# Attention block with top-k and linear heads, slot updates, experts

A Trainium2 kernel in raw Bass, and a series of changes to it. Each change is traced through the code, then its result is given.

The attention part walks 64 pairs g = 4m + q, each holding two 128-row score tiles of one head. TensorE forms the scores, ScalarE copies them to `S`, and VectorE takes the top 8 of each of 16 chunks and derives the cut `thr[q]`. ScalarE's `compare` checks the cut, VectorE's `settle` redoes tiles with flagged rows, ScalarE takes exponentials, GpSimd masks them (VectorE for the last two pairs), and TensorE transposes and weighs them. ScalarE's slot g runs `compare` for pair g - 1, `turned_out` for g - 4, `scores_out` for g + 1, `q_mask` for g + 2 and `exponentials` for g - 2. Most buffers rotate over two or four pairs, and counting semaphores order the engines.

## The inputs

The reference program's inputs, by name, type and shape:

~~~text
x: float32 [2, 512, 128]
ctx_1024: float32 [2, 32, 128]
L0_attn_Wqkv: float32 [384, 128]
L0_attn_bqkv: float32 [384]
L0_attn_q_gamma: float32 [8]
L0_attn_q_beta: float32 [8]
L0_attn_k_gamma: float32 [8]
L0_attn_k_beta: float32 [8]
L0_attn_alpha: float32 [16]
L0_attn_Wproj: float32 [128, 128]
L0_attn_bproj: float32 [128]
L0_xattn_Wq: float32 [128, 128]
L0_xattn_Wk: float32 [128, 128]
L0_xattn_Wv: float32 [128, 128]
L0_xattn_gru_wih: float32 [384, 128]
L0_xattn_gru_whh: float32 [384, 128]
L0_xattn_gru_bih: float32 [384]
L0_xattn_gru_bhh: float32 [384]
L0_xattn_slot_norm_w: float32 [128]
L0_xattn_input_norm_w: float32 [128]
L0_ffn_W_A: float32 [8, 64, 128]
L0_ffn_W_B: float32 [8, 256, 64]
L0_ffn_W_up: float32 [8, 256, 128]
L0_ffn_W_down: float32 [8, 128, 256]
~~~

## The kernel

This version passes the check below. Parts that the changes do not touch are left out, as marked.

~~~python
import concourse.bass as bass
from concourse import mybir
from contextlib import ExitStack
F32 = mybir.dt.float32
U32 = mybir.dt.uint32
ALU = mybir.AluOpType
ACT = mybir.ActivationFunctionType
AX = mybir.AxisListType
B, N, C = 2, 512, 128
H = 16
D = C // H
DV = D + 1
M = 32
EXPERTS, RANK, FF = 8, 64, 256
ITERS = 3
P = 128
TPB = N // P
T = B * TPB
TOPK = max(1, int(N * 0.05))
BH = B * H
LN_EPS, RMS_EPS, ATT_EPS, LIN_EPS = 1e-5, 1e-6, 1e-8, 1e-6
SCALE = C ** -0.5
WIDE = P
REMOVED = -3.0e38
CHUNKS = 16
CHUNK = N // CHUNKS
GROUPS = (["wqkv", "xn0", "xn1", "rows", "bproj", "cols", "proj", "wk_wv", "ctx", "kproj", "qk_fold", "vproj", "wih",
# ... lines 28 to 30 left out
def upto(name):
    return GROUPS.index(name) + 1
def build(nc, x, ctx_in, Wqkv, bqkv, q_gamma, q_beta, k_gamma, k_beta, alpha, Wproj, bproj, Wq, Wk, Wv,
          wih, whh, bih, bhh, slot_w, input_w, W_A, W_B, W_up, W_down, out):
    ctx = ExitStack()
    with ctx:
        def sb(name, shape, dt=F32):
            return ctx.enter_context(nc.sbuf_tensor(name, shape, dt))
        def sem(name):
            return ctx.enter_context(nc.semaphore(name))
# ... lines 41 to 49 left out
        ROW = 3 * C + 4 * D + H
# ... lines 51 to 87 left out
        GR = TPB * 2 * H
# ... lines 89 to 97 left out
        S = [S_all[:, i, :] for i in range(TPB)] + [diff[:, i // 2, (i % 2) * N:(i % 2 + 1) * N] for i in range(TPB)]
        W_all, PT_all = sb("W_all", [P, 2, N]), sb("PT_all", [P, 2, N])
        W = [W_all[:, i, :] for i in range(2)]
        E = [E_all[:, i, :] for i in range(TPB)]
        PT = [PT_all[:, i, :] for i in range(2)]
        lead = [sb(f"lead{i}", [P, 2, CHUNKS, 8]) for i in range(2)]
        upper = [sb(f"upper{i}", [P, 2, 32]) for i in range(2)]
        lower = [sb(f"lower{i}", [P, 2, 9]) for i in range(2)]
        rest = sb("rest", [P, 2, CHUNKS * 3])
# ... lines 107 to 112 left out
        top = sb("top", [P, 32])
        negmax = [sb(f"negmax{i}", [P, 2]) for i in range(4)]
        keep = [sb(f"keep{i}", [P, N], mybir.dt.bfloat16) for i in range(2)]
        zb = sb("zb", [P, 8])
# ... lines 117 to 161 left out
        bank = [ctx.enter_context(nc.psum_tensor(f"bank{i}", [P, 512], F32)) for i in range(4)]
        obank = ctx.enter_context(nc.psum_tensor("obank", [P, 3 * 512], F32))
        flagbank = ctx.enter_context(nc.psum_tensor("flagbank", [P, 512], F32))
        def ob(i):
            return obank[:, i * 512:(i + 1) * 512] if i < 3 else flagbank[:, :]
        def o_at(t):
            return (t // 3) * 512 + (t % 3) * H * DV
        def work(b, i):
            return bank[2 * b + i][:, :] if i < 2 else ob((0, 3, 1, 2)[2 * b + i - 2])
        def gate_bank(b, c):
            return (ob(1), ob(3), bank[0][:, :], bank[1][:, :])[c] if b == 0 else bank[c][:, :]
        RANKED = (2, 5)
        PAIRS = BH * TPB // 2
        def pair(m, q):
            m, q = m + q // 4, q % 4
            if isinstance(m, int) and not 0 <= 4 * m + q < PAIRS:
                return None
            return m, q
        def g_of(pr):
            return 4 * pr[0] + pr[1]
        def head_of(pr):
            h = 2 * pr[0] + pr[1] // 2
            return (h // H, h % H) if isinstance(h, int) else ((h >> 4) & 1, h & (H - 1))
        names = """
            x0_in x1_in wqkv_in rows_in cols_in_s ctx_in_s xw_in ffa_in ffb_in ffu_in ffd_in out_s
            consts small act_c fence dchain pchain achain
            stat_s mv_s veps_s rstd_s xn_s xb_s
            group_ps moved
            qkv_ps qk_sb v_sb dsub dsq dvar gstd_s qk_ready fmax_s fexp fready
            csum_s cpow_s pn_s pnw_s
            qm_ready scores_ps scores_sb lead_s topk_step negmax_s thr_s balance_s missed_s flag_ps flags_s redo cut_s
            exp_done z_saved keep_s masked pt_ps pt_sb av_done
            kv_ps kv_sb kv_own ol_ps o_ready ot_ps ot_sb pr_ps
# ... lines 195 to 230 left out
        def _(pool):
            n = [0]
            def link(ins):
                n[0] += 1
                ins.then_inc(s["pchain"], 1)
                pool.wait_ge(s["pchain"], n[0])
# ... lines 237 to 247 left out
            link(nc.gpsimd.affine_select(out=halves[:, 1:2], in_=halves[:, 1:2], compare_op=ALU.is_ge, fill=0.0,
                                         base=-RANK, pattern=[[0, 1]], channel_multiplier=1))
            pool.sem_inc(s["consts"], 1)
            def power(dst, src, width, what):
                const = (minus_half if what < 0 else plus_half)[0:src.shape[0], 0:1]
                return nc.gpsimd.tensor_tensor(dst, src, const.to_broadcast([src.shape[0], width]), ALU.pow)
# ... lines 254 to 266 left out
            def mask(pr):
                g, q = g_of(pr), pr[1]
                pool.wait_ge(s["cut_s"], g + 1)
                pool.sem_inc(s["fence"], 1)
                for w in range(2):
                    if pair(pr[0], pr[1] - 1) is not None:
                        pool.wait_ge(s["masked"], 2 * g + w - 1)
                        pool.sem_inc(s["fence"], 1)
                    nc.gpsimd.tensor_scalar(keep[w][:, :], S[2 * q + w], thr[q][:, w:w + 1], None,
                                            ALU.is_ge).then_inc(s["keep_s"], 1)
                for w in range(2):
                    e = E[(2 * q + w) % 4]
                    pool.wait_ge(s["exp_done"], 2 * g + w + 1)
                    pool.sem_inc(s["fence"], 1)
                    pool.wait_ge(s["keep_s"], 2 * g + w + 1)
                    nc.gpsimd.tensor_tensor(e, e, keep[w][:, :], ALU.mult).then_inc(s["masked"], 1)
# ... lines 283 to 286 left out
            for q in range(4):
                mask((0, q))
            with pool.Fori(1, PAIRS // 4 - 1) as m:
                for q in range(4):
                    mask((m, q))
            for q in range(2):
                mask((PAIRS // 4 - 1, q))
            def lns(k):
                for b in range(B):
                    pool.wait_ge(s["ln_e"], 2 * k + b + 1)
                    power(rstd1[:, b * TPB:(b + 1) * TPB], veps1[:, b * TPB:(b + 1) * TPB], TPB, -1).then_inc(s["ln_r"], 1)
# ... lines 298 to 308 left out
        def _(pe):
            g = [0]
            def group():
                if g[0] >= 2:
                    pe.wait_ge(s["moved"], g[0] - 1)
                g[0] += 1
                return bank[2 + (g[0] - 1) % 2]
            def transposes(srcs, rows=P):
                bk = group()
                for i, src in enumerate(srcs):
                    last = nc.tensor.transpose(bk[0:src.shape[1], i * rows:(i + 1) * rows], src, ident[0:rows, 0:rows])
                last.then_inc(s["group_ps"], 1)
# ... lines 321 to 333 left out
            def qkv(b):
                pe.wait_ge(s["moved"], upto(f"xn{b}"))
                for j in range(TPB):
                    t = b * TPB + j
                    if t >= 2:
                        pe.wait_ge(s["qk_sb"], t - 1)
                        pe.wait_ge(s["v_sb"], t - 1)
                    nc.tensor.matmul(bank[t % 2][:, 0:3 * C], xnT[:, t * P:(t + 1) * P], wqkvT[:, :],
                                     start=True, stop=True).then_inc(s["qkv_ps"], 1)
            def turned_qk(b):
                pe.wait_ge(s["qk_ready"], b + 1)
                for i in range(2):
                    transposes([qk[:, TPB * b + j, i * C:(i + 1) * C] for j in range(TPB)])
# ... lines 347 to 374 left out
            def scores(pr):
                (b, _), g = head_of(pr), g_of(pr)
                pe.wait_ge(s["qm_ready"], g + 1)
                for w in range(2):
                    if pair(pr[0], pr[1] - 1) is not None:
                        pe.wait_ge(s["scores_sb"], 2 * g + w - 1)
                    nc.tensor.matmul(bank[w][:, :], qm[pr[1] % 2][:, w * P:(w + 1) * P], kT[:, bass.ds(b * N, N)],
                                     start=True, stop=True).then_inc(s["scores_ps"], 1)
            def count_missed(pr):
                q = pr[1]
                if q % 2 == 0:
                    return
                pe.wait_ge(s["missed_s"], 2 * pr[0] + q // 2 + 1)
                if pair(pr[0], q - 2) is not None:
                    pe.wait_ge(s["flags_s"], 2 * pr[0] + q // 2)
                nc.tensor.matmul(flagbank[0:1, 0:4], ones_col[:, :], missed[:, :], start=True, stop=True)
                for i in range(4):
                    last = nc.tensor.matmul(flagbank[0:1, 4:5], ones_col[:, :], missed[:, i:i + 1], start=(i == 0), stop=(i == 3))
                last.then_inc(s["flag_ps"], 1)
            def turn(pr):
                g, q = g_of(pr), pr[1]
                for w in range(2):
                    pe.wait_ge(s["masked"], 2 * g + w + 1)
                    pe.wait_ge(s["pt_sb"], 2 * g + w + 1)
                    for c in range(TPB):
                        last = nc.tensor.transpose(bank[2 + w][:, c * P:(c + 1) * P],
                                                   E[(2 * q + w) % 4][:, c * P:(c + 1) * P], ident[:, :])
                    last.then_inc(s["pt_ps"], 1)
# ... lines 403 to 414 left out
            def slot(m, q):
                for step, ahead in ((turn, -4), (scores, 1), (count_missed, -1), (weigh, -4)):
                    pr = pair(m, q + ahead)
                    if pr is not None:
                        step(pr)
            def down_weights(k):
                transposes([wdn_sb[:, 2 * k + i // 2, (i % 2) * P:(i % 2 + 1) * P] for i in range(4)])
# ... lines 422 to 445 left out
            pe.wait_ge(s["kv_sb"], B)
            with pe.Fori(1, PAIRS // 4 - 1) as m:
                for q in range(4):
                    slot(m, q)
            def linear(b):
                for j in range(TPB):
                    last = nc.tensor.matmul(work(b, j // 2)[:, (j % 2) * H * DV:(j % 2 + 1) * H * DV],
                                            qfT[:, (TPB * b + j) * P:(TPB * b + j + 1) * P], kvb[:, b, :],
                                            start=True, stop=True)
                last.then_inc(s["ol_ps"], 1)
            end = PAIRS // 4 - 1
            for q in range(4):
                slot(end, q)
# ... lines 459 to 480 left out
            def layer_norm(k):
                for b in range(B):
                    pe.wait_ge(s["ln_n"], TPB * (2 * k + b + 1))
                    for j in range(TPB):
                        last = nc.tensor.transpose(work(b, 0)[:, j * P:(j + 1) * P], xn[:, b * TPB + j, :], ident[:, :])
                    last.then_inc(s["ln_t"], 1)
# ... lines 487 to 501 left out
                def slots_part(b, bk, i):
                    return nc.tensor.matmul(work(b, bk), whhT[:, i, :], slots[:, b, :], start=True, stop=(bk == 0))
                def turned_scores(b):
                    pe.wait_ge(s["sct_s"], 2 * it + b + 1)
                    for j in range(TPB):
                        last = nc.tensor.transpose(work(b, 0)[0:M, j * P:(j + 1) * P], sct[:, b, j, :], ident[:, :])
                    last.then_inc(s["sc_t"], 1)
                def token_sums(b):
                    pe.wait_ge(s["srec_s"], 2 * it + b + 1)
                    pe.wait_ge(s["ex_s"], 2 * it + b + 1)
                    for j in range(TPB):
                        last = nc.tensor.matmul(work(b, 1)[:, j * WIDE:(j + 1) * WIDE], ex[:, b, j * P:(j + 1) * P],
                                                srec[:, b:b + 1].to_broadcast([M, WIDE]), start=True, stop=True)
                    last.then_inc(s["den_ps"], 1)
                def spread_inverse(b):
                    pe.wait_ge(s["drc_s"], 2 * it + b + 1)
                    for j in range(TPB):
                        last = nc.tensor.matmul(work(b, 1)[0:M, j * P:(j + 1) * P], drc[:, b, j:j + 1].to_broadcast([P, M]),
                                                ident[:, :], start=True, stop=True)
                    last.then_inc(s["rb_ps"], 1)
# ... lines 522 to 544 left out
            def gates(b):
                pe.wait_ge(s["ln_h"], 2 + (b + 1))
                for c in range(4):
                    if b == 1 and c < 2:
                        pe.wait_ge(s["gh_s"], c + 3)
                    if b == 1 and c == 2:
                        pe.wait_ge(s["ln_h"], 4)
                    nc.tensor.matmul(gate_bank(b, c), waT[:, c, :], hT[:, b, :], start=True, stop=True).then_inc(s["ga_ps"], 1)
            def squared_scores(b):
                pe.wait_ge(s["gh_s"], 7 + b)
                for j in range(TPB):
                    for c in range(4):
                        pe.wait_ge(s["sqg_s"], 4 * b + c + 1)
                        last = nc.tensor.matmul(bank[2 + b][:, j * WIDE:(j + 1) * WIDE],
                                                sqg[b][:, c, j * P:(j + 1) * P], blk[:, c, :], start=(c == 0), stop=(c == 3))
                last.then_inc(s["sc_ps"], 1)
# ... lines 561 to 595 left out
        def _(act):
            act.dma_start(wqkv[:, :, :], Wqkv.rearrange("(g p) c -> p g c", p=P)).then_inc(s["wqkv_in"], 16)
            g = [0]
            def copy(dst, src):
                return nc.scalar.activation(dst, src, ACT.Copy)
            def move(name, dst, rows, width):
                assert GROUPS[g[0]] == name
                act.wait_ge(s["group_ps"], g[0] + 1)
                copy(dst, bank[2 + g[0] % 2][0:rows, 0:width]).then_inc(s["moved"], 1)
                g[0] += 1
# ... lines 606 to 613 left out
            act.wait_ge(s["moved"], upto("rows"))
            nc.scalar.activation(alpha_t[:, :], rowb[:, ROW - H:ROW], ACT.Tanh, scale=0.5).then_inc(s["act_c"], 1)
            def squares(b):
                act.wait_ge(s["dsub"], b + 1)
                nc.scalar.activation(sqd[:, b], diff[:, b], ACT.Square).then_inc(s["dsq"], 1)
            def exps(b):
                act.wait_ge(s["fmax_s"], b + 1)
                nc.scalar.activation(sqd[:, b], diff[:, b], ACT.Exp).then_inc(s["fexp"], 1)
            squares(0)
            squares(1)
            for b in range(B):
                act.wait_ge(s["dvar"], b + 1)
                nc.scalar.activation(gstd[:, b], gveps[:, b], ACT.Sqrt).then_inc(s["gstd_s"], 1)
            move("proj", wprojT[:, :], P, C)
            move("wk_wv", wkvT[:, :, :].rearrange("p a b -> p (a b)"), P, 2 * C)
            move("ctx", pnT[:, :], P, B * M)
            move("kproj", kpT[:, :], P, B * M)
            move("qk_fold", fold[:, :], P, B * M)
            move("vproj", vT[:, :], P, B * M)
            move("wih", wihT[:, :, :].rearrange("p a b -> p (a b)"), P, 3 * C)
            for b in range(B):
                move(f"values{b}", gv[:, b, :], M, 3 * C)
            move("whh", whhT[:, :, :].rearrange("p a b -> p (a b)"), P, 3 * C)
            move("wa", waT[:, :, :].rearrange("p a b -> p (a b)"), P, N)
            for k in range(2):
                move(f"wb{k}", wbT[:, 2 * k:2 * k + 2].rearrange("p a f b -> p (a f b)"), P, N)
            def moved_qk(b):
                move(f"qT{b}", qT[:, b * N:(b + 1) * N], P, N)
                move(f"kT{b}", kT[:, b * N:(b + 1) * N], P, N)
            moved_qk(0)
            exps(0)
            for k in range(4):
                if k == 2:
                    exps(1)
                move(f"wup{k}", wupT[:, 4 * k:4 * k + 4, :].rearrange("p a b -> p (a b)"), P, N)
            moved_qk(1)
            def down_weights(k):
                move(f"wdn{k}", wdnT[:, 2 * k:2 * k + 2].rearrange("p a f b -> p (a f b)"), P, N)
            def q_mask(pr):
                (b, h), g, p = head_of(pr), g_of(pr), pr[1] % 2
                if pair(pr[0], pr[1] - 2) is not None:
                    act.wait_ge(s["scores_ps"], 2 * g - 2)
                act.sem_inc(s["fence"], 1)
                nc.scalar.activation(qm[p][:, :], qT[:, bass.ds(b * N + p * 2 * P, 2 * P)], ACT.Copy,
                                     scale=headmask[:, bass.ds(h, 1)]).then_inc(s["qm_ready"], 1)
            def scores_out(pr):
                g, q = g_of(pr), pr[1]
                for w in range(2):
                    act.wait_ge(s["scores_ps"], 2 * g + w + 1)
                    if pair(pr[0], q - 4) is not None:
                        act.wait_ge(s["masked"], 2 * g + w - 7)
                    nc.scalar.activation(S[2 * q + w], bank[w][:, :], ACT.Copy, scale=float(D) ** -0.5
                                         ).then_inc(s["scores_sb"], 1)
            def compare(pr):
                g, q = g_of(pr), pr[1]
                act.wait_ge(s["thr_s"], g + 1)
                act.sem_inc(s["fence"], 1)
                for w in range(2):
                    if w or pair(pr[0], q - 1) is not None:
                        act.wait_ge(s["balance_s"], 2 * g + w)
                    nc.scalar.activation(signs[:, :], S[2 * q + w], ACT.Sign, bias=thr[q][:, w:w + 1], scale=-1.0,
                                         accum_out=balance[:, 2 * (q % 2) + w:2 * (q % 2) + w + 1]).then_inc(s["balance_s"], 1)
            def exponentials(pr):
                g, q = g_of(pr), pr[1]
                act.wait_ge(s["negmax_s"], g + 1)
                if pair(pr[0], q - 2) is not None:
                    act.wait_ge(s["pt_ps"], 2 * g - 2)
                if q == 0 and pair(pr[0], q - 1) is not None:
                    act.wait_ge(s["z_saved"], pr[0])
                for w in range(2):
                    nc.scalar.activation(E[(2 * q + w) % 4], S[2 * q + w], ACT.Exp, bias=negmax[q][:, w:w + 1],
                                         accum_out=zb[:, 2 * q + w:2 * q + w + 1]).then_inc(s["exp_done"], 1)
                if q == 3:
                    act.wait_ge(s["exp_done"], 2 * g + 2)
                    act.sem_inc(s["fence"], 1)
                    copy(zall[:, bass.ds(pr[0], 1), :], zb[:, :].rearrange("p (o j) -> p o j", o=1)).then_inc(s["z_saved"], 1)
            def turned_out(pr):
                g = g_of(pr)
                for w in range(2):
                    act.wait_ge(s["pt_ps"], 2 * g + w + 1)
                    act.wait_ge(s["av_done"], 2 * g + w + 1)
                    copy(PT[w], bank[2 + w][:, :]).then_inc(s["pt_sb"], 1)
            def slot(m, q):
                first = [(compare, -1), (turned_out, -4)]
                if q % 2:
                    first.reverse()
                for step, ahead in (*first, (scores_out, 1), (q_mask, 2), (exponentials, -2)):
                    pr = pair(m, q + ahead)
                    if pr is not None:
                        step(pr)
            act.sem_inc(s["pt_sb"], 2)
            act.sem_inc(s["av_done"], 2)
            for q in range(-3, 0):
                slot(0, q)
            down_weights(0)
            down_weights(1)
            slot(0, 0)
            down_weights(2)
            down_weights(3)
            move("qf0", qfT[:, 0:N], P, N)
            move("qf1", qfT[:, N:2 * N], P, N)
            slot(0, 1)
            for b in range(B):
                act.wait_ge(s["kv_ps"], b + 1)
                copy(kvb[:, b, :], bank[2 + b][:, 0:H * DV]).then_inc(s["kv_sb"], 1)
            for q in range(2, 4):
                slot(0, q)
            with act.Fori(1, PAIRS // 4 - 1) as m:
                for q in range(4):
                    slot(m, q)
            for q in range(8):
                slot(PAIRS // 4 - 1, q)
            for b in range(B):
                act.wait_ge(s["ot_ps"], b + 1)
                copy(oT[:, b, :], work(b, 0)).then_inc(s["ot_sb"], 1)
            def layer_norm(k, dst):
                for b in range(B):
                    act.wait_ge(s["ln_t"], 2 * k + b + 1)
                    copy(dst[:, b, :], work(b, 0)).then_inc(s["ln_h"], 1)
            layer_norm(0, slots)
            def slot_squares(it, b):
                if it == 0:
                    act.wait_ge(s["ln_h"], b + 1)
                elif it < ITERS:
                    act.wait_ge(s["slot_s"], 2 * (it - 1) + b + 1)
                    act.wait_ge(s["ms_ps"], 2 * (it - 1) + b + 1)
                else:
                    return
                nc.scalar.activation(sqT[:, b, :], slots[:, b, :], ACT.Square).then_inc(s["sl_sq"], 1)
            slot_squares(0, 0)
            slot_squares(0, 1)
            for it in range(ITERS):
                for b in range(B):
                    act.wait_ge(s["ms_ps"], 2 * it + b + 1)
                    if it:
                        act.wait_ge(s["rn_s"], 2 * (it - 1) + b + 1)
                    nc.scalar.activation(mse[:, b, :], work(b, 0)[:, 0:TPB * WIDE:WIDE], ACT.Copy, bias=RMS_EPS).then_inc(s["ms_sb"], 1)
                for b in range(B):
                    act.wait_ge(s["snm_s"], 2 * it + b + 1)
                    if it:
                        act.wait_ge(s["at_s"], 2 * (it - 1) + b + 1)
                    nc.scalar.activation(ex[:, b, :], work(b, 0)[0:M, :], ACT.Exp, bias=snm[:, b:b + 1], scale=SCALE,
                                         accum_out=ssum[:, b:b + 1]).then_inc(s["ex_s"], 1)
                for b in range(B):
                    act.wait_ge(s["hn_ps"], 2 * it + b + 1)
                    nc.scalar.activation(hw[:, b, :], work(b, 0), ACT.Identity, bias=half_hn[:, :], scale=0.5).then_inc(s["hw_s"], 1)
                for b in range(B):
                    act.wait_ge(s["g_ps"], 3 * (2 * it + b) + 1)
                    nc.scalar.activation(rt[:, b, :], work(b, 2), ACT.Tanh, bias=half_rz[:, 0:1], scale=0.5).then_inc(s["rt_s"], 1)
                    act.wait_ge(s["g_ps"], 3 * (2 * it + b) + 3)
                    nc.scalar.activation(zt[:, b, :], work(b, 3), ACT.Tanh, bias=half_rz[:, 1:2], scale=0.5).then_inc(s["zt_s"], 1)
                    if b == 1:
                        slot_squares(it + 1, 0)
# ... lines 767 to 770 left out
            def gates_out(b):
                for c in range(4):
                    act.wait_ge(s["ga_ps"], 4 * b + c + 1)
                    copy(gh[b][:, c, :], gate_bank(b, c)).then_inc(s["gh_s"], 1)
            def gate_tanh(k):
                for f in range(2):
                    kk = 2 * k + f
                    act.wait_ge(s["gu_ps"], kk + 1)
                    if k:
                        act.wait_ge(s["a2_s"], kk - 1)
                    nc.scalar.activation(th[f][:, :], ob(f), ACT.Tanh, scale=0.5).then_inc(s["th_s"], 1)
            gates_out(0)
            gate_tanh(0)
# ... lines 784 to 791 left out
        def _(dve):
            v = nc.vector
            n = [0]
            def link(ins):
                n[0] += 1
                ins.then_inc(s["dchain"], 1)
                dve.wait_ge(s["dchain"], n[0])
# ... lines 799 to 808 left out
            link(v.memset(ones_row[:, :], 1.0))
            dve.sem_inc(s["small"], 1)
            for b in range(B):
                dve.wait_ge(s[f"x{b}_in"], 16)
# ... lines 813 to 847 left out
            def groups(ap):
                return ap.rearrange("p (g d) -> p g d", d=D)
            def each(ap):
                return ap.rearrange("p (g o) -> p g o", o=1).to_broadcast([P, GR, D])
            def qk_flat(b):
                return qk[:, TPB * b:TPB * (b + 1), :].rearrange("p t c -> p (t c)")
# ... lines 854 to 863 left out
                v.tensor_tensor(groups(diff[:, b]), groups(qk_flat(b)), each(gmean[:, b]), ALU.subtract).then_inc(s["dsub"], 1)
            for b in range(B):
                dve.wait_ge(s["dsq"], b + 1)
                link(v.tensor_reduce(gvar[:, b], groups(sqd[:, b]), op=ALU.add, axis=AX.X))
                v.tensor_scalar(gveps[:, b], gvar[:, b], 1.0 / D, LN_EPS, ALU.mult, ALU.add).then_inc(s["dvar"], 1)
            both = lambda a: a[:, :, :].rearrange("p b g -> p (b g)")
            dve.wait_ge(s["gstd_s"], 2)
            link(v.reciprocal(both(grough), both(gstd)))
            link(v.tensor_tensor(both(gprod), both(grough), both(gveps), ALU.mult))
            link(v.scalar_tensor_tensor(out=both(gfix), in0=both(grough), scalar=-0.5, in1=both(gprod), op0=ALU.mult, op1=ALU.mult))
            link(v.scalar_tensor_tensor(out=both(grstd), in0=both(gfix), scalar=1.5, in1=both(grough), op0=ALU.add, op1=ALU.mult))
            dve.wait_ge(s["moved"], upto("ctx"))
            v.tensor_scalar(pnTw[:, :], pnT[:, :], cols[:, 1:2], None, ALU.mult).then_inc(s["pnw_s"], 1)
            for b in range(B):
                dve.wait_ge(s["dsub"], b + 1)
                link(v.tensor_tensor(groups(qk_flat(b)), groups(diff[:, b]), each(grstd[:, b]), ALU.mult))
                x3 = qk[:, TPB * b:TPB * (b + 1), :]
                for last, table, op in ((False, gammab, ALU.mult), (True, betab, ALU.add)):
                    tb = table[:, :, :, :].rearrange("p (o a) h d -> p o (a h d)", o=1).to_broadcast([P, TPB, 2 * C])
                    ins = v.tensor_tensor(x3, x3, tb, op)
                    if last:
                        ins.then_inc(s["qk_ready"], 1)
                    else:
                        link(ins)
            for b in range(B):
                dve.wait_ge(s["qk_ready"], b + 1)
                link(v.tensor_reduce(gmax[:, b], groups(qk_flat(b)), op=ALU.max, axis=AX.X))
                v.tensor_tensor(groups(diff[:, b]), groups(qk_flat(b)), each(gmax[:, b]), ALU.subtract).then_inc(s["fmax_s"], 1)
            for b in range(B):
                dve.wait_ge(s["fexp"], b + 1)
                link(v.tensor_reduce(gden[:, b], groups(sqd[:, b]), op=ALU.add, axis=AX.X))
                link(v.reciprocal(grec[:, b], gden[:, b]))
                v.tensor_tensor(groups(feat[:, TPB * b:TPB * (b + 1), :].rearrange("p t c -> p (t c)")), groups(sqd[:, b]),
                                each(grec[:, b]), ALU.mult).then_inc(s["fready"], 1)
            dve.wait_ge(s["moved"], upto("qk_fold"))
            for i in range(P // (B * M)):
                ins = v.tensor_scalar(foldw[:, i, :], fold[:, :], cols[:, 0:1], None, ALU.mult)
            link(ins)
            steps = [0]
            def step(ins):
                ins.then_inc(s["topk_step"], 1)
                steps[0] += 1
                return steps[0]
            def after(k):
                if k:
                    dve.wait_ge(s["topk_step"], k)
            def leader(pr, w, c):
                g, q = g_of(pr), pr[1]
                if c == 0:
                    dve.wait_ge(s["scores_sb"], 2 * g + w + 1)
                    dve.sem_inc(s["fence"], 1)
                ins = v.max(lead[q % 2][:, w, c, :], S[2 * q + w][:, c * CHUNK:(c + 1) * CHUNK])
                if c == CHUNKS - 1:
                    ins.then_inc(s["lead_s"], 1)
            def first_round(pr, w):
                g, z = g_of(pr), pr[1] % 2
                dve.wait_ge(s["lead_s"], 2 * g + w + 1)
                dve.sem_inc(s["fence"], 1)
                k = step(v.max(upper[z][:, w, 0:8], lead[z][:, w, :, 0:3]))
                step(v.max(lower[z][:, w, 1:9], lead[z][:, w, :, 3:8]))
                return k
            def threshold(pr, first):
                q, z = pr[1], pr[1] % 2
                up = upper[z]
                done = [first, first_round(pr, 1)]
                for r in range(3):
                    for w in range(2):
                        src = lead[z][:, w, :, 0:3] if r == 0 else rest[:, w, :]
                        dst = rest[:, w, :].rearrange("p (c k) -> p c k", k=3) if r == 0 else rest[:, w, :]
                        after(done[w])
                        done[w] = step(v.match_replace(dst, up[:, w, 8 * r:8 * r + 8], src, REMOVED))
                    if r == 0:
                        v.tensor_scalar(negmax[q][:, :], up[:, :, 0], -1.0, None, ALU.mult).then_inc(s["negmax_s"], 1)
                    for w in range(2):
                        after(done[w])
                        done[w] = step(v.max(up[:, w, 8 * r + 8:8 * r + 16], rest[:, w, :]))
                return done[1]
            def merge(pr, part, k):
                q, z = pr[1], pr[1] % 2
                after(k)
                if part == 0:
                    return step(v.tensor_tensor(cand[:, :, :], upper[z][:, :, TOPK - 1:TOPK - 10:-1], lower[z][:, :, :], ALU.min))
                v.tensor_reduce(thr[q][:, :], cand[:, :, :], op=ALU.max, axis=AX.X).then_inc(s["thr_s"], 1)
                return 0
            def find_missed(pr):
                dve.wait_ge(s["balance_s"], 2 * g_of(pr) + 2)
                dve.sem_inc(s["fence"], 1)
                v.tensor_scalar(missed[:, :], balance[:, :], float(N - 1 - 2 * (TOPK - 1)), None,
                                ALU.is_lt).then_inc(s["missed_s"], 1)
            def whole_row(pr, w):
                row_ = S[2 * pr[1] + w]
                k = 0
                for r in range(4):
                    if k:
                        dve.wait_ge(s["redo"], k)
                    v.max(top[:, 8 * r:8 * r + 8], row_ if r == 0 else W[0]).then_inc(s["redo"], 1)
                    k += 1
                    if r < 3:
                        dve.wait_ge(s["redo"], k)
                        v.match_replace(W[0], top[:, 8 * r:8 * r + 8], row_ if r == 0 else W[0], REMOVED).then_inc(s["redo"], 1)
                        k += 1
                dve.wait_ge(s["redo"], k)
                v.tensor_copy(thr[pr[1]][:, w:w + 1], top[:, TOPK - 1:TOPK]).then_inc(s["redo"], 1)
                dve.wait_ge(s["redo"], k + 1)
                dve.sem_clear(s["redo"])
            def settle(first, second):
                dve.wait_ge(s["flags_s"], 2 * first[0] + first[1] // 2 + 1)
                dve.sem_inc(s["fence"], 1)
                with dve.If(dve.value_load(flags[0:1, 4:5], min_val=0, max_val=4 * P)):
                    for i in range(4):
                        with dve.If(dve.value_load(flags[0:1, i:i + 1], min_val=0, max_val=P)):
                            whole_row((first, second)[i // 2], i % 2)
                dve.sem_inc(s["cut_s"], 2)
            MERGE, FIND, READ = (0, 2), 4, 9
            def first_leaders(pr, last, found):
                for c in range(CHUNKS):
                    if pr is not None:
                        leader(pr, 0, c)
                    if last is not None and c in MERGE:
                        found = merge(last, MERGE.index(c), found)
            def second_leaders(pr, last):
                for c in range(CHUNKS):
                    if pr is not None:
                        leader(pr, 1, c)
                    if last is not None and last[1] % 2 and c == FIND:
                        find_missed(last)
                    if last is not None and last[1] % 2 and c == READ:
                        dve.wait_ge(s["flag_ps"], 2 * last[0] + last[1] // 2 + 1)
                        v.tensor_copy(flags[:, :], flagbank[0:1, 0:5]).then_inc(s["flags_s"], 1)
            def turn(m):
                for q in range(4):
                    second_leaders((m, q), pair(m, q - 1))
                    first = first_round((m, q), 0)
                    if q % 2 == 0 and pair(m, q - 2) is not None:
                        settle(pair(m, q - 2), pair(m, q - 1))
                    found = threshold((m, q), first)
                    first_leaders(pair(m, q + 1), (m, q), found)
                dve.wait_ge(s["topk_step"], steps[0])
                dve.sem_clear(s["topk_step"])
                steps[0] = 0
            last = (PAIRS // 4 - 1, 3)
            first_leaders((0, 0), None, 0)
            turn(0)
            with dve.Fori(1, PAIRS // 4 - 1) as m:
                turn(m)
            turn(PAIRS // 4 - 1)
            second_leaders(None, last)
            settle((PAIRS // 4 - 1, 2), last)
            dve.wait_ge(s["masked"], 2 * PAIRS - 4)
            for q in range(2, 4):
                for w in range(2):
                    dve.wait_ge(s["exp_done"], 2 * (PAIRS - 4 + q) + w + 1)
                    e = E[(2 * q + w) % 4]
                    v.scalar_tensor_tensor(out=e, in0=S[2 * q + w], scalar=thr[q][:, w:w + 1], in1=e,
                                           op0=ALU.is_ge, op1=ALU.mult).then_inc(s["masked"], 1)
            def share(b, a, j0, j1):
                products = []
                for j in range(j0, j1):
                    if a == 0:
                        src = obank[:, o_at(TPB * b + j):o_at(TPB * b + j) + H * DV].rearrange("p (h e) -> p h e", e=DV)
                        z = zall[:, b * H // 2:(b + 1) * H // 2, :].rearrange("p m (i j) -> p (m i) j", j=TPB)[:, :, j]
                        ins = v.scalar_tensor_tensor(out=den[:, b, a, j, :], in0=z, scalar=ATT_EPS, in1=src[:, :, D],
                                                     op0=ALU.mult, op1=ALU.add)
                    else:
                        src = work(b, j // 2)[:, (j % 2) * H * DV:(j % 2 + 1) * H * DV].rearrange("p (h e) -> p h e", e=DV)
                        ins = v.tensor_scalar(den[:, b, a, j, :], src[:, :, D], LIN_EPS, None, ALU.add)
                    products.append(src)
                link(ins)
                link(v.reciprocal(rden[:, b, a, j0:j1].rearrange("p j h -> p (j h)"), den[:, b, a, j0:j1].rearrange("p j h -> p (j h)")))
                link(v.tensor_tensor(wden[:, b, a, j0:j1], rden[:, b, a, j0:j1],
                                     mix[:, a, :].rearrange("p (o h) -> p o h", o=1).to_broadcast([P, j1 - j0, H]), ALU.mult))
                for j, src in zip(range(j0, j1), products):
                    ins = v.tensor_tensor((o_s, o_l)[a][:, b, j, :].rearrange("p (h d) -> p h d", d=D), src[:, :, 0:D],
                                          wden[:, b, a, j, :].rearrange("p (h o) -> p h o", o=1).to_broadcast([P, H, D]), ALU.mult)
                link(ins)
            def mixed(b):
                v.tensor_tensor(o_tok[:, b], o_s[:, b], o_l[:, b], ALU.add).then_inc(s["o_ready"], 1)
            dve.wait_ge(s["ol_ps"], 1)
            share(0, 1, 0, TPB)
            dve.wait_ge(s["av_done"], BH * TPB // 2 + 2)
            dve.wait_ge(s["z_saved"], BH // 4)
            share(0, 0, 0, TPB - 1)
            dve.wait_ge(s["av_done"], BH * TPB + 2)
            share(0, 0, TPB - 1, TPB)
            mixed(0)
            dve.wait_ge(s["z_saved"], BH // 2)
            share(1, 0, 0, TPB)
            dve.wait_ge(s["ol_ps"], 2)
            share(1, 1, 0, TPB)
            mixed(1)
            def layer_norm(k, added, new, old):
                for b in range(B):
                    dve.wait_ge(s[added], b + 1)
                    flat = "p j c -> p (j c)"
                    link(v.tensor_tensor(new[:, b].rearrange(flat), work(b, 1), old[:, b].rearrange(flat), ALU.add))
                    for j in range(TPB):
                        ins = v.bn_stats(stats[:, b * TPB + j, :], new[:, b, j, :])
                    link(ins)
                    for j in range(TPB):
                        ins = v.bn_aggr(mv[:, b * TPB + j, :], stats[:, b * TPB + j, :])
                    link(ins)
                    v.tensor_scalar(veps1[:, b * TPB:(b + 1) * TPB], mv[:, b * TPB:(b + 1) * TPB, 1], LN_EPS, None,
                                    ALU.add).then_inc(s["ln_e"], 1)
                for b in range(B):
                    dve.wait_ge(s["ln_r"], 2 * k + b + 1)
                    for j in range(TPB):
                        t = b * TPB + j
                        v.tensor_scalar(xn[:, t, :], new[:, b, j, :], mv[:, t, 0:1], rstd1[:, t:t + 1],
# ... lines 1072 to 1115 left out
            def squares(b):
                for c in range(4):
                    dve.wait_ge(s["gh_s"], 4 * b + c + 1)
                    v.tensor_tensor(sqg[b][:, c, :], gh[b][:, c, :], gh[b][:, c, :], ALU.mult).then_inc(s["sqg_s"], 1)
            def scores_read(b):
                dve.wait_ge(s["sc_ps"], b + 1)
                v.tensor_copy(s2[:, b], bank[2 + b][:, 0:TPB * WIDE].rearrange("p (j e) -> p j e", e=WIDE)[:, :, 0:EXPERTS]
                              ).then_inc(s["s2_s"], 1)
            def ranks(b):
                dve.wait_ge(s["sr_s"], b + 1)
                for j in range(TPB):
                    ins = v.max(m8[:, b, j, :], sr[:, b, j, :])
                link(ins)
                for j in range(TPB):
                    v.max_index(ix[:, b, j, :], m8[:, b, j, :], sr[:, b, j, :])
                link(v.tensor_tensor(sdif[:, b, :], m8[:, b, :, 1], m8[:, b, :, 0], ALU.subtract))
                dve.sem_inc(s["sd_s"], 1)
                link(v.tensor_copy(ixf[:, b, :, :], ix[:, b, :, 0:2]))
            def weights(b):
# ... lines 1135 to 1158 left out
            def silu_times_up(k):
                for f in range(2):
                    dve.wait_ge(s["th_s"], 2 * k + f + 1)
                    if k >= 2:
                        dve.wait_ge(s["y_ps"], k - 1)
                    link(v.scalar_tensor_tensor(out=a1[f][:, :], in0=th[f][:, :], scalar=1.0, in1=ob(f),
                                                op0=ALU.add, op1=ALU.mult))
                    v.tensor_tensor(a2[2 * (k % 2) + f], a1[f][:, :], ob(2 + f), ALU.mult).then_inc(s["a2_s"], 1)
# ... lines 1167 to 1184 left out
_INS = ["x", "ctx_1024", "L0_attn_Wqkv", "L0_attn_bqkv", "L0_attn_q_gamma", "L0_attn_q_beta", "L0_attn_k_gamma",
# ... lines 1186 to 1188 left out
_OUTS = [((2, 512, 128), "float32")]
def kernel(**inputs):
# ... lines 1191 to 1196 left out
    for name in _INS:
        a = _np.ascontiguousarray(inputs[name])
        arrays[f"in_{name}_dram"] = a
        args.append(nc.dram_tensor(f"in_{name}_dram", a.shape, _mybir.dt.from_np(a.dtype), kind="ExternalInput").ap())
    for i, (shape, dtype) in enumerate(_OUTS):
        dt = _mybir.dt.from_np(_np.dtype(dtype))
        args.append(nc.dram_tensor(f"out_{i}_dram", shape, dt, kind="ExternalOutput").ap())
# ... lines 1204 to 1208 left out
~~~

## The check

Each version is built for the chip and then run in the instruction-level simulator with its race detector on. The run must end, and the outputs must be finite and agree with the reference within bounds. A version can fail by a data race (a PSUM bank conflict among them), a semaphore race, a deadlock, NaN or inf, wrong values, a read of memory that it has not written, or a refusal by the build. The simulator fills memory that was never written with NaN and refuses most reads of bytes that still belong to an earlier tile.

## Change 1, to the kernel above

~~~diff
--- before.py
+++ after.py
@@ -673,6 +673,7 @@
                         act.wait_ge(s["balance_s"], 2 * g + w)
                     nc.scalar.activation(signs[:, :], S[2 * q + w], ACT.Sign, bias=thr[q][:, w:w + 1], scale=-1.0,
                                          accum_out=balance[:, 2 * (q % 2) + w:2 * (q % 2) + w + 1]).then_inc(s["balance_s"], 1)
+                nc.scalar.activation(negmax[q][:, :], upper[q % 2][:, :, 0], ACT.Copy, scale=-1.0).then_inc(s["negmax_s"], 1)
             def exponentials(pr):
                 g, q = g_of(pr), pr[1]
                 act.wait_ge(s["negmax_s"], g + 1)
@@ -919,6 +920,9 @@
                 g, z = g_of(pr), pr[1] % 2
                 dve.wait_ge(s["lead_s"], 2 * g + w + 1)
                 dve.sem_inc(s["fence"], 1)
+                if w == 0 and pair(pr[0], pr[1] - 2) is not None:
+                    dve.wait_ge(s["negmax_s"], g - 1)
+                    dve.sem_inc(s["fence"], 1)
                 k = step(v.max(upper[z][:, w, 0:8], lead[z][:, w, :, 0:3]))
                 step(v.max(lower[z][:, w, 1:9], lead[z][:, w, :, 3:8]))
                 return k
@@ -974,7 +978,7 @@
                         with dve.If(dve.value_load(flags[0:1, i:i + 1], min_val=0, max_val=P)):
                             whole_row((first, second)[i // 2], i % 2)
                 dve.sem_inc(s["cut_s"], 2)
-            MERGE, FIND, READ = (0, 2), 4, 9
+            MERGE, FIND, READ = (0, 2), 5, 10
             def first_leaders(pr, last, found):
                 for c in range(CHUNKS):
                     if pr is not None:
~~~

The change adds a ScalarE write of negmax[q] from upper in compare, keeps the VectorE one in threshold, makes first_round wait on negmax_s, and moves FIND and READ to 5 and 10. Two things are to be checked: whether negmax_s reaching g + 1 or g - 1 proves the writes and reads relied upon, and whether both engines' accesses to negmax[q] are ordered by semaphores.

Pair g now raises negmax_s twice: by the `tensor_scalar` in threshold and by the activation ending compare. Pairs 0 and 1 alone can give three increments, so g + 1 by itself does not prove pair g. But exponentials for g runs in ScalarE slot g + 2, behind compare for g in slot g + 1. That compare waited for thr_s g + 1, raised by a VectorE reduction issued behind the `tensor_scalar`. VectorE's own g earlier increments meet g - 1. The read of upper by compare for g - 2 is ordered by scores_sb: second_leaders for g waits for 2g + 2, raised by scores_out in slot g - 1 behind that compare. The Trainium skill's PSUM page calls both queues strict FIFO.

For negmax[q], thr_s puts VectorE's write before ScalarE's, and both store the same negated column 0. ScalarE's read follows its write behind compare for g + 1, whose wait for balance_s 2g + 3, raised by an activation later than the write, covers it; for the last pair turned_out's wait for pt_ps 123 does. VectorE's write for g + 4 follows scores_sb 2g + 10 from slot g + 3, behind exponentials for g. FIND 5 still precedes READ 10. Both places hold.

Verdict: it passes the check.

Result: the version passed the check.

## Change 2, on top of change 1

~~~diff
--- before.py
+++ after.py
@@ -936,8 +936,6 @@
                         dst = rest[:, w, :].rearrange("p (c k) -> p c k", k=3) if r == 0 else rest[:, w, :]
                         after(done[w])
                         done[w] = step(v.match_replace(dst, up[:, w, 8 * r:8 * r + 8], src, REMOVED))
-                    if r == 0:
-                        v.tensor_scalar(negmax[q][:, :], up[:, :, 0], -1.0, None, ALU.mult).then_inc(s["negmax_s"], 1)
                     for w in range(2):
                         after(done[w])
                         done[w] = step(v.max(up[:, w, 8 * r + 8:8 * r + 16], rest[:, w, :]))
@@ -978,7 +976,7 @@
                         with dve.If(dve.value_load(flags[0:1, i:i + 1], min_val=0, max_val=P)):
                             whole_row((first, second)[i // 2], i % 2)
                 dve.sem_inc(s["cut_s"], 2)
-            MERGE, FIND, READ = (0, 2), 5, 10
+            MERGE, FIND, READ = (0, 2), 4, 9
             def first_leaders(pr, last, found):
                 for c in range(CHUNKS):
                     if pr is not None:
~~~

The change deletes the VectorE write of negmax[q] in threshold, leaving the one in compare and the negmax_s wait in first_round, and sets FIND and READ to 4 and 9. Two things are to be checked: whether compare can always reach its negmax_s increment without needing work behind first_round's wait, and whether that wait orders compare's read of upper before its next overwrite.

The negmax_s increment of pair g - 2 ends compare in ScalarE slot g - 1, and first_round for g waits for g - 1. That compare needs thr_s g - 1, raised by merge in the first_leaders call that loads pair g - 1, ahead of second_leaders for g - 1. The new activation adds no wait to compare. Before first_round for g, second_leaders for g has already waited for scores_sb 2g + 2, which scores_out raises later in the same slot g - 1. ScalarE has therefore issued that compare already, and nothing behind first_round is needed. exponentials for g, in slot g + 2, needs g + 1, which compare for g supplies one slot earlier.

Only compare raises negmax_s now, once per pair. The count g - 1 therefore means that the activations of pairs 0 to g - 2 have completed, including the read of `upper[q % 2]` for g - 2. The `v.max` calls that overwrite that buffer for both values of `w` come after the wait. ScalarE's queue is strict FIFO by the Trainium skill's TensorE page, so the increments come in pair order.

Verdict: it passes the check.

Result: the version passed the check.

## Change 3, on top of change 2

~~~diff
--- before.py
+++ after.py
@@ -976,7 +976,7 @@
                         with dve.If(dve.value_load(flags[0:1, i:i + 1], min_val=0, max_val=P)):
                             whole_row((first, second)[i // 2], i % 2)
                 dve.sem_inc(s["cut_s"], 2)
-            MERGE, FIND, READ = (0, 2), 4, 9
+            MERGE, FIND, READ = (1, 3), 4, 9
             def first_leaders(pr, last, found):
                 for c in range(CHUNKS):
                     if pr is not None:
~~~

The change moves the two merge parts in first_leaders from after leader chunks 0 and 2 to after chunks 1 and 3. Two things are to be checked: whether each merge part still waits for the topk_step value of the data it reads, and whether thr_s still rises early enough for compare to increment negmax_s and balance_s before VectorE waits on them.

In the first pair of a turn, threshold returns `done[1]` = 16. merge part 0, now after chunk 1, calls `after(16)` before it reads upper and lower. The step count includes the maxima into lower, steps 2 and 4. It writes cand as step 17 and returns that number. Part 1, after chunk 3, calls `after(17)` and reduces cand into thr[q]. The numbers travel through `found`, so moving the chunks changes neither wait, and topk_step is cleared only after the turn's last first_leaders.

Inside first_leaders the leader waits only at chunk 0, ahead of both parts before and after the move. thr_s g + 1 is therefore raised within the call that loads pair g + 1. The first VectorE waits that need it come later: balance_s 2g + 2 in second_leaders for g + 1 when g is odd, scores_sb 2g + 5 in the first_leaders call that loads g + 2, since that scores_out comes behind compare for g, and negmax_s g + 1 in first_round for g + 2. compare for g runs in ScalarE slot g + 1 and can raise both once thr_s is there.

For the last pair `pr` is None, yet chunks 1 and 3 still run their merge parts.

Verdict: it passes the check.

Result: the version passed the check.

## Change 4, on top of change 2

~~~diff
--- before.py
+++ after.py
@@ -996,8 +996,6 @@
                 for q in range(4):
                     second_leaders((m, q), pair(m, q - 1))
                     first = first_round((m, q), 0)
-                    if q % 2 == 0 and pair(m, q - 2) is not None:
-                        settle(pair(m, q - 2), pair(m, q - 1))
                     found = threshold((m, q), first)
                     first_leaders(pair(m, q + 1), (m, q), found)
                 dve.wait_ge(s["topk_step"], steps[0])
@@ -1010,8 +1008,8 @@
                 turn(m)
             turn(PAIRS // 4 - 1)
             second_leaders(None, last)
-            settle((PAIRS // 4 - 1, 2), last)
             dve.wait_ge(s["masked"], 2 * PAIRS - 4)
+            dve.wait_ge(s["cut_s"], PAIRS)
             for q in range(2, 4):
                 for w in range(2):
                     dve.wait_ge(s["exp_done"], 2 * (PAIRS - 4 + q) + w + 1)
~~~

The change removes both calls of settle, in turn and after the last second_leaders, and adds a VectorE wait for cut_s to reach PAIRS before the final masking. Two things are to be checked: whether rows counted in flags still have the right thr[q] when they are masked, and whether cut_s still reaches the values awaited by mask and by the new wait.

compare counts signs of `thr[q]` minus the row, and find_missed marks rows whose balance is below 463, meaning, ties aside, that more than 24 scores exceed the cut. settle reads those flags and calls whole_row to rewrite thr[q] for the tiles that hold such rows. With both calls gone, a flagged row keeps a cut that is too low and would retain more than 25 scores. That is one fault, but masking must run before it can show.

cut_s is raised by `dve.sem_inc(s["cut_s"], 2)` inside settle, twice the unit per two pairs, 64 in all. Without the calls it stays at 0. GpSimd's mask for pair 0 waits for cut_s 1 and stops, so masked stays 0. In ScalarE slot (0, 3), scores_out for pair 4 waits for masked 2 * 4 + 0 - 7 = 1 and stops with scores_sb at 8.

VectorE, loading pair 4 in first_leaders, waits for scores_sb 9. TensorE's turn for pair 0 waits for masked 1. VectorE never gets as far as the added wait for 64, which could not be met either.

Verdict: it deadlocks.

Result: the version deadlocked.

~~~text
DeadlockException: Deadlock detected!
simulate(): machine quiescent with 6 timeline(s) still parked — deadlock:
  The program has branches, so an instruction said to be still to come may never run.
  Core 0: PL is stuck at I-122 (EventSemaphore, just before kernel.py:275): cut_s (Sem154) is 0 and must be >= 1. Nothing found on this core adds to it.
  Core 0: DVE is stuck at I-3033 (EventSemaphore, just before kernel.py:916): scores_sb (Sem144) is 8 and must be >= 9. ACT I-1911 (Activation, kernel.py:665) would add 1, but ACT is stuck at it; 15 more instructions would add to it.
  Core 0: SP is stuck at I-80 (DMACopy, kernel.py:228): acc_s (Sem210) is 0 and must be >= 8. DVE I-4158 (TensorScalarPtr, kernel.py:1155) would add 1, but comes 749 instructions after I-3033, where DVE is stuck; 15 more instructions would add to it.
[cut]
~~~
